# A change to a kernel

A Trainium2 kernel in raw Bass. Each change is traced through the code before it is run; then its result is given, and at the end why.

## The inputs

From the reference program:

~~~python
kernel_name = 'mk_adaln_attn_ffn_d2_seqx_r8_8de148'
~~~

The reference program's inputs, by name, type and shape:

~~~text
x: float32 [16, 128, 128]
cond_1024: float32 [16, 128]
L0_attn_key: float32 [256, 2, 128]
L0_attn_value: float32 [256, 2, 128]
L0_attn_in_proj_weight: float32 [384, 128]
L0_attn_out_weight: float32 [128, 128]
L0_cond2_weight_matrix: float32 [256, 128]
L0_cond2_W_proj: float32 [128, 128]
L0_cond2_b_proj: float32 [128]
L0_ffn_W_fc: float32 [512, 128]
L0_ffn_b_fc: float32 [512]
L0_ffn_A_fc: float32 [16, 128]
L0_ffn_B_fc: float32 [512, 16]
L0_ffn_W_proj: float32 [128, 512]
L0_ffn_b_proj: float32 [128]
L0_ffn_A_proj: float32 [16, 512]
L0_ffn_B_proj: float32 [128, 16]
L1_cond_Wx: float32 [128, 128]
L1_cond_Wh: float32 [128, 128]
L1_cond_b: float32 [128]
L1_attn_w_a: float32 [128, 128]
L1_attn_w_x: float32 [128, 128]
L1_attn_w_out: float32 [128, 64]
L1_attn_mat_v_real: float32 [64, 64]
L1_attn_mat_v_imag: float32 [64, 64]
L1_attn_last_hidden_real: float32 [64]
L1_attn_last_hidden_imag: float32 [64]
L1_cond2_Wxz: float32 [128, 128]
L1_cond2_bxz: float32 [128]
L1_cond2_Whz: float32 [128, 128]
L1_cond2_bhz: float32 [128]
L1_cond2_Wxr: float32 [128, 128]
L1_cond2_bxr: float32 [128]
L1_cond2_Whr: float32 [128, 128]
L1_cond2_bhr: float32 [128]
L1_cond2_Wxh: float32 [128, 128]
L1_cond2_bxh: float32 [128]
L1_cond2_Whh: float32 [128, 128]
L1_cond2_bhh: float32 [128]
L1_cond2_Whq: float32 [128, 128]
L1_cond2_bhq: float32 [128]
L1_ffn_Win: float32 [128, 64]
L1_ffn_bin_: float32 [64]
L1_ffn_W1: float32 [64, 16]
L1_ffn_b1: float32 [64, 16]
L1_ffn_W2: float32 [64, 16]
L1_ffn_b2: float32 [64]
L1_ffn_Wout: float32 [64, 128]
L1_ffn_bout: float32 [128]
~~~

## The kernel

This version passes the check below. Parts that the changes do not touch are left out, as marked.

~~~python
from contextlib import ExitStack
import numpy as np
import concourse.bass as bass
import concourse.mybir as mybir
F32 = mybir.dt.float32
F16 = mybir.dt.float16
BF16 = mybir.dt.bfloat16
I32 = mybir.dt.int32
ACT = mybir.ActivationFunctionType
ALU = mybir.AluOpType
AX = mybir.AxisListType
B, T, D = 16, 128, 128
TOK = B * T
# ... lines 14 to 17 left out
NI = 64
NK = 8
CT = 8
CH = CT * B
NCH = T // CT
TILE = 512
NT = TOK // TILE
HB = B // 2
NEWTON_PER_CHUNK = 3
RSQRT_MAGIC = float(0x5f3759df)
RSQRT_STEPS = 3
QMAX = 127.0
ROUND = 12582912.0
def bc(ap, axis, n):
    v = ap.unsqueeze(axis)
    return v.to_broadcast(list(v.shape[:axis]) + [n] + list(v.shape[axis + 1:]))
def build(nc, d, out):
    with ExitStack() as ctx:
        def sb(name, shape, dt=F32):
            return ctx.enter_context(nc.sbuf_tensor(name, shape, dt))
        def sem(name):
            return ctx.enter_context(nc.semaphore(name))
        psum = ctx.enter_context(nc.psum_tensor("psum", [128, 8, 512], F32))
        bank = [psum[:, i, :] for i in range(8)]
        x_all = sb("x_all", [128, TOK])
        cond = sb("cond", [128, B])
        w_qkv = sb("w_qkv", [128, 3, 128])
        w_o = sb("w_o", [128, 128])
        ident = sb("ident", [128, 128])
        ones = sb("ones", [128, 128])
        kmask = sb("kmask", [128, 8])
        vmask = sb("vmask", [128, 8])
        rep_f = sb("rep_f", [128, CT, 128])
        rep = sb("rep", [128, CT, 128], BF16)
        c2_w = sb("c2_w", [128, 3, 128])
        c2_b = sb("c2_b", [128, 1])
        w_ff = sb("w_ff", [128, 2, F])
        a_ff = sb("a_ff", [R, 128 + F])
# ... lines 56 to 62 stand in the diff
        v_ri = sb("v_ri", [64, 2, 128])
        a_t = sb("a_t", [128, 128])
# ... lines 65 to 71 stand in the diff
        b_in = sb("b_in", [128, 1])
        w1 = sb("w1", [128, NK])
        b1 = sb("b1", [128, NK])
        w2 = sb("w2", [128, NK])
        b2 = sb("b2", [64, 1])
        w_y = sb("w_y", [128, 128])
        b_y = sb("b_y", [128, 1])
# ... lines 79 to 112 left out
        w_eff = sb("w_eff", [128, 2, F])
        u_c2 = sb("u_c2", [128, B])
# ... lines 115 to 120 stand in the diff
        c_lo = sb("c_lo", [128, B], F16)
        r_hi = sb("r_hi", [128, B], F16)
        r_lo = sb("r_lo", [128, B], F16)
        h_rnn = sb("h_rnn", [128, 2, CT, B])
        ax = sb("ax", [128, 2, 2, NI])
        ax2 = sb("ax2", [128, 2, 2, NI])
        mag = sb("mag", [128, 2, NI])
        rsq = sb("rsq", [128, 2, NI])
        rsq_t = sb("rsq_t", [128, 2, NI])
        rsq_u = sb("rsq_u", [128, 2, NI])
        root = sb("root", [128, 2, NI])
        den_a = sb("den_a", [128, NI])
        inv_a = sb("inv_a", [128, NI])
        fac_a = sb("fac_a", [128, NI])
        a4 = sb("a4", [128, NI, 4])
# ... lines 136 to 141 stand in the diff
        vinv_r = sb("vinv_r", [128, 128])
        vinv_i = sb("vinv_i", [128, 128])
        g_out = sb("g_out", [128, 2, 3, 128])
        g_r = sb("g_r", [128, B])
        g_z = sb("g_z", [128, B])
        g_omz = sb("g_omz", [128, B])
        g_zh = sb("g_zh", [128, B])
        g_ht = sb("g_ht", [128, B])
        g_p = sb("g_p", [128, B])
        rh = sb("rh", [128, B])
        rh_hi = sb("rh_hi", [128, B], F16)
        rh_lo = sb("rh_lo", [128, B], F16)
        hg = sb("hg", [128, 2, CT, B])
        hg_hi = sb("hg_hi", [128, B], F16)
        hg_lo = sb("hg_lo", [128, B], F16)
# ... lines 157 to 164 stand in the diff
            sem(n) for n in ("c_prod", "c_sum", "c_max", "c_sub", "c_exp", "c_tot", "c_rec", "c_wts"))
        (w_dve, w_pe, w_act) = (sem(n) for n in ("setup_dve", "setup_pe", "setup_act"))
        (s_qin, s_qkv, s_qpar, s_kbd, s_v1, s_v2, s_vs, s_vrep, s_vbd, s_sc, s_pmax, s_psub, s_exp, s_psum, s_prec,
         s_pt, s_ptb, s_pv, s_att, s_attt, s_attc, s_o, s_res) = (sem(n) for n in (
             "s_qin", "s_qkv", "s_qpar", "s_kbd", "s_v1", "s_v2", "s_vs", "s_vrep", "s_vbd", "s_sc", "s_pmax",
             "s_psub", "s_exp", "s_psum", "s_prec", "s_pt", "s_ptb", "s_pv", "s_att", "s_attt", "s_attc", "s_o",
# ... lines 171 to 178 stand in the diff
             "u_mm", "u_cp", "s_init", "s_m", "s_red", "s_s", "y_mm", "x_1", "v_inv", "v_out"))
# ... lines 180 to 187 stand in the diff
            sp.dma_start(x_all[:, :], d["x"]).then_inc(ld_x, 16)
            sp.dma_start(cond[:, :], d["cond"]).then_inc(ld_x, 16)
            for dst, src in ((w_qkv[:, :, :], "w_qkv"), (w_o[:, :], "w_o"), (ident[:, :], "ident"),
                             (kmask[:, :], "kmask"), (vmask[:, :], "vmask"), (rep_f[:, :, :], "rep")):
                sp.dma_start(dst, d[src]).then_inc(ld_att, 16)
            for dst, src in ((a_t[:, :], "a_t"), (a_n[:, :], "a_n")):
                sp.dma_start(dst, d[src]).then_inc(ld_v, 16)
            for dst, src in ((w_ff[:, :, :], "w_ff"), (a_ff[:, :], "a_ff"), (b_ff[:, :], "b_ff"),
# ... lines 196 to 204 stand in the diff
                sp.dma_start(dst, d[src]).then_inc(ld_l1, 16)
            with sp.Fori(0, NCH // 2) as p:
                sp.wait_ge(q_x, p + 1)
# ... lines 208 to 214 stand in the diff
            pool.memset(q_par[:, :, :, :], 0.0).then_inc(zeros_set, 1)
            pool.memset(pt_par[:, :, :, :], 0.0).then_inc(zeros_set, 1)
            pool.memset(vinv_r[:, :], 0.0).then_inc(zeros_set, 1)
            pool.memset(g_out[:, :, :, :], 0.0).then_inc(zeros_set, 1)
            pool.memset(vinv_i[:, :], 0.0).then_inc(zeros_set, 1)
            pool.memset(s_end[:, :, :], 0.0).then_inc(zeros_set, 1)
            pool.wait_ge(ld_att, ATT_LOADS)
            pool.tensor_copy(rep[:, :, :], rep_f[:, :, :]).then_inc(rep_set, 1)
            pool.wait_ge(ld_rec, 16)
            pool.tensor_copy(w_hi[:, :, :], w_rec[:, :, :]).then_inc(split_w, 1)
# ... lines 225 to 233 stand in the diff
            pe.wait_ge(w_dve, 2)
            pe.matmul(bank[7][:, 0:1], ones[:, :], fro[:, 0:1], start=True, stop=True).then_inc(w_pe, 1)
            for t in range(NT):
# ... lines 237 to 239 left out
                pe.matmul(bank[t % 2][:, :], ones[:, :], prod[:, t, :], start=True, stop=True).then_inc(c_sum, 1)
            pe.wait_ge(ld_att, ATT_LOADS)
            pe.wait_ge(w_dve, 7)
            pe.matmul(bank[6][0:2, 0:128], wmax[:, :], ident[:, :], start=True, stop=True).then_inc(w_pe, 1)
# ... lines 244 to 247 left out
            for k in range(FB):
                mm = pe.matmul(bank[5][:, 128 * k:128 * k + 128], a_ff[:, 128 + 128 * k:256 + 128 * k],
# ... lines 250 to 273 left out
            def attention(c, par, last):
# ... lines 275 to 300 left out
                for h in range(2):
                    mm = pe.transpose(bank[5][:, 128 * h:128 * h + 128], probs[:, 8 * h:8 * h + 8, :], ident[:, :])
# ... lines 303 to 306 left out
                for g in range(4):
                    for h in range(2):
                        for o in range(2):
                            mm = pe.matmul(bank[6][32 * g:32 * g + 32, 64 * h:64 * h + 64],
# ... lines 311 to 329 left out
            for t in range(NT):
# ... lines 331 to 342 left out
                for k in range(FB):
                    pe.wait_ge(f_ge, FB * t + k + 1)
                    mm = pe.matmul(bank[6][:, :], w_eff[:, 1, 128 * k:128 * k + 128], g_ff[:, t % 2, k, :],
                                   start=(k == 0), stop=(k == FB - 1))
                mm.then_inc(f_pr, 1)
# ... lines 348 to 364 stand in the diff
                pe.matmul(ps, w_hi[:, w, :], hi, start=False, stop=False, skip_group_check=True)
                lo_ready()
                pe.matmul(ps, w_lo[:, w, :], lo, start=False, stop=False, skip_group_check=True)
# ... lines 368 to 385 stand in the diff
                        hi, lo = (c_hi, c_lo) if start else (r_hi, r_lo)
# ... lines 387 to 452 stand in the diff
        def _(act):
            for t in range(NT):
                act.wait_ge(c_sub, t + 1)
                act.activation(wts[:, TILE * t:TILE * t + TILE], prod[:, t, :], ACT.Exp,
                               scale=float(D) ** -0.5).then_inc(c_exp, 1)
            act.wait_ge(w_pe, 6)
            act.activation(u_c2[:, :], bank[3][:, 0:B], ACT.Gelu, bias=c2_b[:, 0:1]).then_inc(w_act, 1)
            def newton_ev(n):
                act.wait_ge(n_x, n + 1)
                act.activation(xx[:, :, :], bank[7][:, 128:384], ACT.Copy).then_inc(n_ev, 1)
            def attention(c, par, last):
# ... lines 464 to 468 left out
                for o in range(2):
                    src = bank[5][:, 0:256].rearrange("p (h g o s) -> p h g o s", h=2, g=4, o=2)[:, :, :, o, :]
                    dst = pt_par[:, o, :, :].rearrange("p h (g o s) -> p h g o s", g=4, o=2)[:, :, :, o, :]
# ... lines 472 to 483 left out
            attention(NCH - 1, 1, True)
            for t in range(NT):
                for k in range(FB):
                    act.wait_ge(f_fc, FB * t + k + 1)
                    if t >= 2 and k == 0:
# ... lines 489 to 529 stand in the diff
            dve.wait_ge(ld_v, V_LOADS)
            dve.tensor_tensor(dd[:, :], a_n[:, :], a_n[:, :], ALU.mult).then_inc(w_dve, 1)
            dve.wait_ge(w_dve, 1)
            dve.tensor_reduce(fro[:, 0:1], dd[:, :], AX.X, ALU.add).then_inc(w_dve, 1)
# ... lines 534 to 683 left out
            dve.tensor_copy(vinv_r[0:64, 0:64], xx[0:64, 1, 0:64]).then_inc(v_inv, 1)
            dve.tensor_copy(vinv_r[64:128, 64:128], xx[64:128, 1, 64:128]).then_inc(v_inv, 1)
            dve.tensor_copy(vinv_i[0:64, 0:64], xx[0:64, 1, 64:128]).then_inc(v_inv, 1)
            dve.tensor_scalar(vinv_i[64:128, 64:128], xx[64:128, 1, 0:64], -1.0, None, ALU.mult).then_inc(v_inv, 1)
            dve.wait_ge(ld_l1, L1_LOADS)
            dve.tensor_copy(h0_3[:, 1:3], h0_ri[:, :]).then_inc(h0_set, 1)
            dve.tensor_scalar(h0_3[:, 0:1], h0_ri[:, 1:2], -1.0, None, ALU.mult).then_inc(h0_set, 1)
            dve.wait_ge(o_mm, 1)
            for h in range(2):
                rows = slice(64 * h, 64 * h + 64)
# ... lines 694 to 737 stand in the diff
                dve.wait_ge(a_fac, c1 + 1)
                dve.tensor_tensor(a4[:, :, 0:4:3], bc(ax[:, 0, 0, :], 2, 2), bc(fac_a[:, :], 2, 2), ALU.mult)
# ... lines 740 to 777 stand in the diff
                        dve.tensor_tensor(rh_hi[:, :], g_r[:, :], before, ALU.mult).then_inc(g_rh16, 1)
                        dve.tensor_tensor(rh[:, :], g_r[:, :], before, ALU.mult).then_inc(g_rh, 1)
                        dve.wait_ge(g_rh, n + 1)
                        dve.tensor_tensor(rh_lo[:, :], rh[:, :], rh_hi[:, :], ALU.subtract).then_inc(g_rlo, 1)
                        dve.wait_ge(g_zs, n + 1)
# ... lines 783 to 810 stand in the diff
                        dve.tensor_tensor(g_p[:, :], g_omz[:, :], g_ht[:, :], ALU.mult).then_inc(g_ps, 1)
# ... lines 812 to 852 stand in the diff
    from concourse.bass_utils import run_bass_kernel_spmd
    a = {k: np.asarray(v) for k, v in inputs.items()}
    cat, col = np.concatenate, lambda v: v.reshape(-1, 1)
    v_re, v_im = a["L1_attn_mat_v_real"], a["L1_attn_mat_v_imag"]
    w_a, w_x = (a[n].reshape(NI, 2, D).transpose(2, 1, 0) for n in ("L1_attn_w_a", "L1_attn_w_x"))
# ... lines 858 to 862 left out
    arrays = {
# ... lines 864 to 873 left out
        "w_ff": np.stack([a["L0_ffn_W_fc"].T, a["L0_ffn_W_proj"].T.reshape(FB, 128, D).transpose(1, 0, 2).reshape(128, F)], 1),
        "a_ff": cat([a["L0_ffn_A_fc"], a["L0_ffn_A_proj"]], 1),
        "b_ff": cat([a["L0_ffn_B_fc"].T, a["L0_ffn_B_proj"].T], 1),
        "bias_ff": cat([a["L0_ffn_b_fc"].reshape(FB, 128).T, col(a["L0_ffn_b_proj"])], 1),
        "c2_w": np.stack([a["L0_cond2_W_proj"], a["L0_cond2_weight_matrix"][:D], a["L0_cond2_weight_matrix"][D:]], 1),
# ... lines 879 to 891 stand in the diff
        "b_in": twice(col(a["L1_ffn_bin_"])),
        "w1": pairs(a["L1_ffn_W1"]),
        "b1": pairs(a["L1_ffn_b1"]),
        "w2": pairs(a["L1_ffn_W2"]),
        "b2": col(a["L1_ffn_b2"]),
# ... lines 897 to 907 left out
~~~

## The check

Each version is built for the chip and then run in the instruction-level simulator with its race detector on. The run must end, and the outputs must be finite and agree with the reference within bounds. A version can fail by a data race, a semaphore race, a deadlock, NaN or inf, wrong values, a read of memory that it has not written, or a refusal by the build. The simulator fills memory that was never written with NaN and refuses most reads of bytes that still belong to an earlier tile. The race detector takes semaphore waits and drains, with what follows from them, as order. Queue order serves between TensorE's matmuls and transposes, except in the row-tile case below; on another engine it does not order a compute instruction's write after an earlier compute instruction's read, whatever the distance. It also counts as data races, when nothing orders them, two engines on one PSUM bank and 32-partition quadrant, reads included; two matmuls from different row tiles of one tiling mode into one bank and quadrant; and two Pool instructions in which different Q7 cores both read or both write the same 16 partitions, the cores being counted from each operand's start partition. A wait on an engine's compute instruction covers its earlier compute instructions. Most reads of SBUF or PSUM bytes last written under another tensor's name are refused, padding included.

## Change 1, to the kernel above

~~~diff
--- before.py
+++ after.py
@@ -56,7 +56,6 @@
         b_ff = sb("b_ff", [R, F + 128])
         bias_ff = sb("bias_ff", [128, FB + 1])
         w_rnn = sb("w_rnn", [128, 128])
-        b_rnn = sb("b_rnn", [1, 128])
         w_rec = sb("w_rec", [128, 4, 128])
         w_ax = sb("w_ax", [128, 4, NI])
         w_out2 = sb("w_out2", [128, 128])
@@ -65,7 +64,7 @@
         a_n = sb("a_n", [128, 128])
         h0_ri = sb("h0_ri", [128, 2])
         w_gx = sb("w_gx", [128, 3, 128])
-        b_gx = sb("b_gx", [2, 3, 128])
+        b_in4 = sb("b_in4", [2, 4, 128])
         w_q = sb("w_q", [128, 128])
         b_q = sb("b_q", [128, 1])
         w_in = sb("w_in", [128, 128])
@@ -115,6 +114,9 @@
         u_pr = sb("u_pr", [128, B])
         logits = sb("logits", [128, 2, TILE])
         g_ff = sb("g_ff", [128, 2, FB, TILE])
+        b_s = sb("b_s", [2, 3, 4, 128], BF16)
+        b_r1 = sb("b_r1", [2, 4, 128])
+        ones_b = sb("ones_b", [2, 128], BF16)
         w_hi = sb("w_hi", [128, 4, 128], F16)
         w_lo = sb("w_lo", [128, 4, 128], F16)
         c_hi = sb("c_hi", [128, B], F16)
@@ -136,6 +138,7 @@
         xc = sb("xc", [128, 2, 3, CT + 1, HB])
         h0_3 = sb("h0_3", [128, 3])
         m3 = sb("m3", [128, NI, 2, 3])
+        u_first = sb("u_first", [128, HB, 2])
         s_w = sb("s_w", [128, HB, 2])
         s_end = sb("s_end", [128, HB, 2])
         s_all = sb("s_all", [128, 2, NI])
@@ -157,8 +160,8 @@
         y_g = sb("y_g", [128, 2 * CH])
         s_ff = sb("s_ff", [128, 2 * CH])
         relu = sb("relu", [128, NK, 2 * CH])
-        w2y = sb("w2y", [128, NK, 128])
-        o_bias = sb("o_bias", [128, 1])
+        w2_d = sb("w2_d", [128, NK, 64])
+        g_s = sb("g_s", [64, 2 * CH])
         ld_x, ld_att, ld_ff, ld_v, ld_rec, ld_l1 = (sem(n) for n in ("ld_x", "ld_att", "ld_ff", "ld_v", "ld_rec", "ld_l1"))
         zeros_set, rep_set, q_setup, h0_set, s_div = (sem(n) for n in ("zeros_set", "rep_set", "q_setup", "h0_set", "s_div"))
         (c_prod, c_sum, c_max, c_sub, c_exp, c_tot, c_rec, c_wts) = (
@@ -171,8 +174,8 @@
              "s_res"))
         (n_t, n_d, n_x, n_ev) = (sem(n) for n in ("n_t", "n_d", "n_x", "n_ev"))
         (f_lg, f_lgc, f_fc, f_ge, f_pr, f_x) = (sem(n) for n in ("f_lg", "f_lgc", "f_fc", "f_ge", "f_pr", "f_x"))
-        (split_w, split_c, r_mm, r_h16, r_h, r_low) = (
-            sem(n) for n in ("split_w", "split_c", "r_mm", "r_h16", "r_h", "r_low"))
+        (split_w, split_b, split_c, r_mm, r_h16, r_h, r_low) = (
+            sem(n) for n in ("split_w", "split_b", "split_c", "r_mm", "r_h16", "r_h", "r_low"))
         (a_mm, a_cp, a_sq, a_mag, a_y, a_yy, a_myy, a_den, a_inv, a_root, a_fac, a_a4, a_xc, a_roll, a_xn, u_mm, u_cp, s_init, s_m, s_red, s_s,
          y_mm, x_1, v_inv, v_out) = (sem(n) for n in (
              "a_mm", "a_cp", "a_sq", "a_mag", "a_y", "a_yy", "a_myy", "a_den", "a_inv", "a_root", "a_fac", "a_a4", "a_xc", "a_roll", "a_xn",
@@ -180,8 +183,8 @@
         (g_rmm, g_zmm, g_cmm, g_rs, g_zs, g_oz, g_hs, g_rh16, g_rh, g_rlo, g_zhs, g_ps, g_h16, g_h, g_hlo) = (
             sem(n) for n in ("g_rmm", "g_zmm", "g_cmm", "g_rs", "g_zs", "g_oz", "g_hs", "g_rh16", "g_rh", "g_rlo",
                              "g_zhs", "g_ps", "g_h16", "g_h", "g_hlo"))
-        (y_pe, y_cp, i_mm, i_cp, q_re, q_mm, q_x, w2_set, o_set, o_mm, o_cp, stored) = (sem(n) for n in (
-            "y_pe", "y_cp", "i_mm", "i_cp", "q_re", "q_mm", "q_x", "w2_set", "o_set", "o_mm", "o_cp", "stored"))
+        (y_pe, y_cp, i_mm, i_cp, q_re, q_mm, q_x, w2_set, o_mm, g_mm, g_cp, stored) = (sem(n) for n in (
+            "y_pe", "y_cp", "i_mm", "i_cp", "q_re", "q_mm", "q_x", "w2_set", "o_mm", "g_mm", "g_cp", "stored"))
         block = ctx.enter_context(nc.Block())
         @block.sync
         def _(sp):
@@ -196,9 +199,9 @@
                              (bias_ff[:, :], "bias_ff"), (c2_w[:, :, :], "c2_w"), (c2_b[:, :], "c2_b")):
                 sp.dma_start(dst, d[src]).then_inc(ld_ff, 16)
             sp.dma_start(w_rec[:, :, :], d["w_rec"]).then_inc(ld_rec, 16)
-            for dst, src in ((w_rnn[:, :], "w_rnn"), (b_rnn[:, :], "b_rnn"), (w_ax[:, :, :], "w_ax"),
+            for dst, src in ((w_rnn[:, :], "w_rnn"), (w_ax[:, :, :], "w_ax"),
                              (w_out2[:, :], "w_out2"), (v_ri[:, :, :], "v_ri"), (h0_ri[:, :], "h0_ri"),
-                             (w_gx[:, :, :], "w_gx"), (b_gx[:, :, :], "b_gx"), (w_q[:, :], "w_q"),
+                             (w_gx[:, :, :], "w_gx"), (b_in4[:, :, :], "b_in4"), (w_q[:, :], "w_q"),
                              (b_q[:, :], "b_q"), (w_in[:, :], "w_in"), (b_in[:, :], "b_in"), (w1[:, :], "w1"),
                              (b1[:, :], "b1"), (w2[:, :], "w2"), (b2[:, :], "b2"), (w_y[:, :], "w_y"),
                              (b_y[:, :], "b_y")):
@@ -208,7 +211,7 @@
                 sp.dma_start(out[:, bass.ds(p * 2 * CH, 2 * CH)],
                              x_all[:, bass.ds(p * 2 * CH, 2 * CH)]).then_inc(stored, 16)
             sp.wait_ge(stored, 16 * (NCH // 2))
-        ATT_LOADS, FF_LOADS, V_LOADS, L1_LOADS = 16 * 6, 16 * 6, 16 * 2, 16 * 18
+        ATT_LOADS, FF_LOADS, V_LOADS, L1_LOADS = 16 * 6, 16 * 6, 16 * 2, 16 * 17
         @block.gpsimd
         def _(pool):
             pool.memset(ones[:, :], 1.0).then_inc(zeros_set, 1)
@@ -225,9 +228,26 @@
             pool.wait_ge(split_w, 1)
             pool.tensor_tensor(w_lo[:, :, :], w_rec[:, :, :], w_hi[:, :, :], ALU.subtract).then_inc(split_w, 1)
             pool.wait_ge(ld_l1, L1_LOADS)
-            for k in range(NK):
-                pool.tensor_scalar(w2y[:, k, :], w_y[:, :], w2[:, k:k + 1], None, ALU.mult).then_inc(w2_set, 1)
+            pool.wait_ge(split_w, 2)
+            for i, half in enumerate((slice(0, 64), slice(64, 128))):
+                if i:
+                    pool.wait_ge(w2_set, 1)
+                pool.tensor_tensor(w2_d[half, :, :], bc(ident[half, half], 1, NK), bc(w2[half, :], 2, 64),
+                                   ALU.mult).then_inc(w2_set, 1)
+            pool.wait_ge(w2_set, 2)
+            pool.memset(ones_b[:, :], 1.0).then_inc(split_b, 1)
+            pool.tensor_copy(b_s[:, 0, :, :], b_in4[:, :, :]).then_inc(split_b, 1)
+            pool.wait_ge(split_b, 2)
+            pool.tensor_tensor(b_r1[:, :, :], b_in4[:, :, :], b_s[:, 0, :, :], ALU.subtract).then_inc(split_b, 1)
+            pool.wait_ge(split_b, 3)
+            pool.tensor_copy(b_s[:, 1, :, :], b_r1[:, :, :]).then_inc(split_b, 1)
+            pool.wait_ge(split_b, 4)
+            pool.tensor_tensor(b_s[:, 2, :, :], b_r1[:, :, :], b_s[:, 1, :, :], ALU.subtract).then_inc(split_b, 1)
         ZEROS = 7
+        FFN_AT = ({0: (1,), 1: (2,), 2: (3, 4), 3: (5, 6), 4: (7,)}, {5: (0,)})
+        RELU_AT = ({0: (5,), 1: (6,), 3: (7,)}, {4: (0,), 5: (1, 2), 6: (3, 4)})
+        def gate(w, par):
+            return bank[2 * par + w % 2][:, CH * (w // 2):CH * (w // 2) + CH]
         @block.tensor
         def _(pe):
             pe.wait_ge(zeros_set, ZEROS)
@@ -348,17 +368,26 @@
             pe.wait_ge(ld_l1, L1_LOADS)
             pe.wait_ge(f_x, NT)
             for k in range(2):
-                pe.matmul(bank[7][:, 128 * k:128 * k + 128], v_ri[:, k, :], w_out2[0:64, :],
-                          start=True, stop=True)
-            pe.matmul(bank[7][:, 256:257], w_y[0:64, :], b2[:, :], start=True, stop=True).then_inc(o_mm, 1)
+                mm = pe.matmul(bank[7][:, 128 * k:128 * k + 128], v_ri[:, k, :], w_out2[0:64, :],
+                               start=True, stop=True)
+            mm.then_inc(o_mm, 1)
             pe.wait_ge(split_w, 2)
-            pe.wait_ge(w2_set, NK)
+            pe.wait_ge(split_b, 5)
+            pe.wait_ge(w2_set, 2)
             pe.wait_ge(split_c, 2)
+            pe.wait_ge(v_out, 6)
+            def bias(ps, w, first):
+                for part in range(3):
+                    pe.matmul(ps, b_s[:, part, w, :], ones_b[:, :], start=(first and part == 0), stop=False,
+                              skip_group_check=True)
             def rnn_in(k, par):
-                pe.matmul(bank[5][:, CH * par:CH * par + CH], w_rnn[:, :], x_all[:, bass.ds(k * CH, CH)],
-                          start=True, stop=False, skip_group_check=True)
-                pe.matmul(bank[5][:, CH * par:CH * par + CH], b_rnn[:, :], ones[0:1, :], start=False, stop=False,
+                ps = bank[5][:, CH * par:CH * par + CH]
+                bias(ps, 3, True)
+                pe.matmul(ps, w_rnn[:, :], x_all[:, bass.ds(k * CH, CH)], start=False, stop=False,
                           skip_group_check=True)
+            def gate_x(w, par, c):
+                pe.matmul(gate(w, par), w_gx[:, w, :], x_all[:, bass.ds(c * CH, CH)], start=False,
+                          stop=False, skip_group_check=True)
             def four(ps, w, hi, lo, hi_ready, lo_ready, done):
                 hi_ready()
                 pe.matmul(ps, w_lo[:, w, :], hi, start=False, stop=False, skip_group_check=True)
@@ -368,18 +397,42 @@
                 pe.matmul(ps, w_hi[:, w, :], lo, start=False, stop=True, skip_group_check=True).then_inc(done, 1)
             def nothing():
                 pass
-            def tick(k, par, rnn, scan, gru, y_, ffn, pair):
-                c1, c2, c3 = k - 1, k - 2, k - 3
+            def scan_ax(par, parts):
+                for i in parts:
+                    h, w = i // 4, i % 4
+                    mm = pe.matmul(bank[4][64 * h:64 * h + 64, NI * w:NI * w + NI], w_ax[:, w, :],
+                                   h_rnn[:, par, :, HB * h:HB * h + HB], start=True, stop=True)
+                    if i == 7:
+                        mm.then_inc(a_mm, 1)
+            def scan_y(par, parts):
+                for i in parts:
+                    h, w = i // 3, i % 3
+                    ps = bank[6][:, 0:CH].rearrange("p (t b) -> p t b", b=B)[:, :, HB * h:HB * h + HB]
+                    rhs = s_all[:, w, :] if w < 2 else xc[:, par, 1, 1:CT + 1, :]
+                    mm = pe.matmul(ps, g_out[:, h, w, :], rhs, start=(i == 0), stop=(i == 5),
+                                   skip_group_check=True)
+                    if i == 5:
+                        mm.then_inc(y_mm, 1)
+            def ffn_g(pair, kks):
+                for kk in kks:
+                    pe.wait_ge(q_re, NK * pair + kk + 1)
+                    mm = pe.matmul(bank[7][0:64, 0:2 * CH], w2_d[:, kk, :], relu[:, kk, :],
+                                   start=(kk == 0), stop=(kk == NK - 1))
+                    if kk == NK - 1:
+                        mm.then_inc(g_mm, 1)
+            def tick(k, par, rnn, front, scan, gru, y_, ffn, pair):
+                c1, c2, c3, c4 = k - 1, k - 2, k - 3, k - 4
+                odd = 1 - par
                 for j in range(CT):
                     if gru:
-                        n = CT * c2 + j
-                        start = isinstance(c2, int) and c2 == 0 and j == 0
-                        cols = slice(CH * par + B * j, CH * par + B * j + B)
+                        n = CT * c3 + j
+                        start = isinstance(c3, int) and c3 == 0 and j == 0
+                        cols = slice(B * j, B * j + B)
                         hi, lo = (c_hi, c_lo) if start else (hg_hi, hg_lo)
-                        four(bank[0][:, cols], 1, hi[:, :], lo[:, :],
+                        four(gate(0, odd)[:, cols], 1, hi[:, :], lo[:, :],
                              nothing if start else lambda: pe.wait_ge(g_h16, n),
                              nothing if start else lambda: pe.wait_ge(g_hlo, n), g_rmm)
-                        four(bank[1][:, cols], 2, hi[:, :], lo[:, :], nothing, nothing, g_zmm)
+                        four(gate(1, odd)[:, cols], 2, hi[:, :], lo[:, :], nothing, nothing, g_zmm)
                     if rnn:
                         m = CT * k + j
                         start = isinstance(k, int) and k == 0 and j == 0
@@ -387,66 +440,66 @@
                         four(bank[5][:, CH * par + B * j:CH * par + B * j + B], 0, hi[:, :], lo[:, :],
                              nothing if start else lambda: pe.wait_ge(r_h16, m),
                              nothing if start else lambda: pe.wait_ge(r_low, m), r_mm)
-                    if gru:
-                        four(bank[2 + par][:, cols], 3, rh_hi[:, :], rh_lo[:, :],
-                             lambda: pe.wait_ge(g_rh16, n + 1), lambda: pe.wait_ge(g_rlo, n + 1), g_cmm)
-                    if scan and j == 0:
+                    if front and j == 0:
                         pe.wait_ge(r_h, CT * c1 + CT)
-                        for h in range(2):
-                            for w in range(4):
-                                mm = pe.matmul(bank[4][64 * h:64 * h + 64, NI * w:NI * w + NI], w_ax[:, w, :],
-                                               h_rnn[:, 1 - par, :, HB * h:HB * h + HB], start=True, stop=True)
-                        mm.then_inc(a_mm, 1)
-                    if y_ and j == 1:
-                        pe.wait_ge(g_h, CT * c3 + CT)
-                        half = 1 - par
-                        pe.matmul(bank[6][:, CH * half:CH * half + CH], w_q[:, :], hg[:, half, :, :],
+                        if not (isinstance(c1, int) and c1 == 0):
+                            pe.wait_ge(u_cp, c1)
+                        scan_ax(odd, (0, 1))
+                    if front and j == 1:
+                        scan_ax(odd, (4, 5))
+                    if y_ and j == 2:
+                        pe.wait_ge(g_h, CT * c4 + CT)
+                        pe.matmul(bank[6][:, CH * par:CH * par + CH], w_q[:, :], hg[:, par, :, :],
                                   start=True, stop=True).then_inc(y_pe, 1)
                     if scan and j == 3:
-                        if isinstance(c1, int) and c1 == 0:
-                            pe.wait_ge(v_inv, 4)
+                        bias(gate(0, par), 0, True)
+                        bias(gate(1, par), 1, True)
+                        bias(gate(2, par), 2, False)
+                    if scan and j == 4:
+                        pe.wait_ge(s_s, c2 + 1)
+                        if y_:
+                            pe.wait_ge(y_cp, c4 + 1)
+                        scan_y(par, (0, 1))
+                    if scan and j == 5:
+                        scan_y(par, (4, 5))
+                    if scan and j == 6:
+                        pe.wait_ge(x_1, c2 + 1)
+                        gate_x(0, par, c2)
+                    if front and j == 7:
+                        pe.wait_ge(a_xc, c1 + 1)
+                        pe.wait_ge(a_roll, c1 + 1)
+                        pe.matmul(bank[4][:, 256:384], vinv_r[:, :], xc[:, odd, 1:3, 0:CT, :],
+                                  start=True, stop=False)
+                    if gru:
+                        four(gate(2, odd)[:, cols], 3, rh_hi[:, :], rh_lo[:, :],
+                             lambda: pe.wait_ge(g_rh16, n + 1), lambda: pe.wait_ge(g_rlo, n + 1), g_cmm)
+                    if front and j == 0:
+                        scan_ax(odd, (2, 3))
+                    if front and j == 1:
+                        scan_ax(odd, (6, 7))
+                    if scan and j == 4:
+                        scan_y(par, (2, 3))
+                    if scan and j == 6:
+                        gate_x(1, par, c2)
+                        gate_x(2, par, c2)
+                    if ffn and par == 1 and j == 3:
+                        pe.wait_ge(y_cp, c4 + 1)
+                        if isinstance(pair, int) and pair > 0:
+                            pe.wait_ge(q_x, pair)
+                        pe.matmul(bank[7][:, 256:512], w_in[:, :], y_g[:, :], start=True, stop=True).then_inc(i_mm, 1)
+                    if ffn:
+                        ffn_g(pair, FFN_AT[par].get(j, ()))
+                    if ffn and par == 0 and j == 5:
+                        pe.wait_ge(g_cp, pair + 1)
+                        pe.matmul(bank[7][:, 256:512], w_y[0:64, :], g_s[:, :], start=True, stop=True).then_inc(q_mm, 1)
+                    if front and j == 7:
                         pe.wait_ge(a_xn, c1 + 1)
-                        x_ri = xc[:, 1 - par, 1:3, 0:CT, :]
-                        x_nr = xc[:, 1 - par, 0:2, 0:CT, :]
-                        pe.matmul(bank[4][:, 256:384], vinv_r[:, :], x_ri, start=True, stop=False)
-                        pe.matmul(bank[4][:, 256:384], vinv_i[:, :], x_nr, start=False, stop=True).then_inc(u_mm, 1)
-                    if ffn and par == 0 and j == 2:
-                        pe.wait_ge(y_cp, c3 + 1)
-                        pe.matmul(bank[6][:, 256:512], w_in[:, :], y_g[:, :], start=True, stop=True).then_inc(i_mm, 1)
-                    if ffn and (par == 0 and j >= 4 or par == 1 and j < 4):
-                        kk = j - 4 if par == 0 else j + 4
-                        pe.wait_ge(q_re, NK * pair + kk + 1)
-                        mm = pe.matmul(bank[7][:, 0:2 * CH], w2y[:, kk, :], relu[:, kk, :],
-                                       start=(kk == 0), stop=(kk == NK - 1))
-                        if kk == NK - 1:
-                            mm.then_inc(q_mm, 1)
-                    if scan and j == 6:
-                        pe.wait_ge(s_s, c1 + 1)
-                        if y_:
-                            pe.wait_ge(y_cp, c3 + 1)
-                        if isinstance(c1, int) and c1 == 0:
-                            pe.wait_ge(v_out, 6)
-                        for h in range(2):
-                            ps = bank[6][:, 0:CH].rearrange("p (t b) -> p t b", b=B)[:, :, HB * h:HB * h + HB]
-                            for w in range(3):
-                                rhs = s_all[:, w, :] if w < 2 else xc[:, 1 - par, 1, 1:CT + 1, :]
-                                mm = pe.matmul(ps, g_out[:, h, w, :], rhs, start=(h == 0 and w == 0),
-                                               stop=(h == 1 and w == 2), skip_group_check=True)
-                        mm.then_inc(y_mm, 1)
-                    if j == CT - 1 and rnn is True and not (isinstance(k, int) and k == NCH - 1):
-                        pe.wait_ge(r_h, CT * k + CT)
-                        rnn_in(k + 1, 1 - par)
-                    if scan and j == CT - 1:
-                        pe.wait_ge(x_1, c1 + 1)
-                        if gru:
-                            pe.wait_ge(g_oz, CT * c2 + CT)
-                        at = slice(CH * (1 - par), CH * (1 - par) + CH)
-                        for w, at_bank in ((0, 0), (1, 1), (2, 3 - par)):
-                            ps = bank[at_bank][:, at]
-                            pe.matmul(ps, w_gx[:, w, :], x_all[:, bass.ds(c1 * CH, CH)], start=True,
-                                      stop=False, skip_group_check=True)
-                            pe.matmul(ps, b_gx[:, w, :], ones[0:2, :], start=False, stop=False,
-                                      skip_group_check=True)
+                        pe.matmul(bank[4][:, 256:384], vinv_i[:, :], xc[:, odd, 0:2, 0:CT, :],
+                                  start=False, stop=True).then_inc(u_mm, 1)
+                    if j == 7 and rnn is True and not (isinstance(k, int) and k == NCH - 1):
+                        pe.wait_ge(r_h16, CT * k + CT)
+                        rnn_in(k + 1, odd)
+            pe.wait_ge(v_inv, 4)
             rnn_in(0, 0)
             run_ticks(pe, tick)
         @block.scalar
@@ -489,41 +542,72 @@
                         act.wait_ge(f_pr, t - 1)
                     act.activation(g_ff[:, t % 2, k, :], bank[2 + k][:, :], ACT.Gelu,
                                    bias=bias_ff[:, k:k + 1]).then_inc(f_ge, 1)
-            def tick(k, par, rnn, scan, gru, y_, ffn, pair):
-                c1, c2, c3 = k - 1, k - 2, k - 3
+            act.wait_ge(ld_l1, L1_LOADS)
+            act.wait_ge(h0_set, 2)
+            def square_step(c1, i):
+                act.wait_ge(a_y, (RSQRT_STEPS + 1) * c1 + i + 1)
+                act.activation(rsq_t[:, :, :], rsq[:, :, :], ACT.Square).then_inc(a_yy, 1)
+            def tick(k, par, rnn, front, scan, gru, y_, ffn, pair):
+                c1, c2, c3, c4 = k - 1, k - 2, k - 3, k - 4
+                odd = 1 - par
                 for j in range(CT):
+                    cols = slice(B * j, B * j + B)
                     if gru:
-                        n = CT * c2 + j
-                        cols = slice(CH * par + B * j, CH * par + B * j + B)
+                        n = CT * c3 + j
                         act.wait_ge(g_rmm, n + 1)
-                        act.activation(g_r[:, :], bank[0][:, cols], ACT.Sigmoid).then_inc(g_rs, 1)
+                        act.activation(g_r[:, :], gate(0, odd)[:, cols], ACT.Sigmoid).then_inc(g_rs, 1)
                         act.wait_ge(g_zmm, n + 1)
-                        act.activation(g_z[:, :], bank[1][:, cols], ACT.Sigmoid).then_inc(g_zs, 1)
-                        act.activation(g_omz[:, :], bank[1][:, cols], ACT.Sigmoid,
+                        act.activation(g_z[:, :], gate(1, odd)[:, cols], ACT.Sigmoid).then_inc(g_zs, 1)
+                        act.activation(g_omz[:, :], gate(1, odd)[:, cols], ACT.Sigmoid,
                                        scale=-1.0).then_inc(g_oz, 1)
                     if rnn:
                         m = CT * k + j
                         act.wait_ge(r_mm, m + 1)
                         ps = bank[5][:, CH * par + B * j:CH * par + B * j + B]
                         act.activation(h_rnn[:, par, j, :], ps, ACT.Tanh).then_inc(r_h, 1)
+                        act.activation(r_hi[:, :], ps, ACT.Tanh).then_inc(r_h16, 1)
+                    if ffn and par == 0 and j == 5:
+                        act.wait_ge(g_mm, pair + 1)
+                        act.activation(g_s[:, :], bank[7][0:64, 0:2 * CH], ACT.Identity,
+                                       bias=b2[:, 0:1]).then_inc(g_cp, 1)
+                    if front and j in (4, 5, 6):
+                        square_step(c1, j - 4)
+                    if front and j == 7:
+                        roll = xc[:, odd, :, 0, :]
+                        if isinstance(c1, int) and c1 == 0:
+                            act.activation(roll, h0_3[:, :].unsqueeze(2).to_broadcast([128, 3, HB]),
+                                           ACT.Copy).then_inc(a_roll, 1)
+                        else:
+                            act.activation(roll, xc[:, par, :, CT, :], ACT.Copy).then_inc(a_roll, 1)
+                        act.wait_ge(a_xc, c1 + 1)
+                        act.activation(xc[:, odd, 0, 1:CT + 1, :], xc[:, odd, 2, 1:CT + 1, :], ACT.Copy,
+                                       scale=-1.0).then_inc(a_xn, 1)
                     if gru:
                         act.wait_ge(g_cmm, n + 1)
-                        act.activation(g_ht[:, :], bank[2 + par][:, cols], ACT.Tanh).then_inc(g_hs, 1)
-                    if scan and j == 0:
+                        act.activation(g_ht[:, :], gate(2, odd)[:, cols], ACT.Tanh).then_inc(g_hs, 1)
+                    if front and j == 1:
                         act.wait_ge(a_mm, c1 + 1)
                         act.activation(ax2[:, :, :, :], bank[4][:, 0:256], ACT.Square).then_inc(a_sq, 1)
+                    if front and j == 2:
                         act.activation(ax[:, :, :, :], bank[4][:, 0:256], ACT.Copy).then_inc(a_cp, 1)
-                    if y_ and j == 1:
-                        half = 1 - par
-                        act.wait_ge(y_pe, c3 + 1)
-                        act.activation(y_g[:, CH * half:CH * half + CH], bank[6][:, CH * half:CH * half + CH],
+                    if y_ and j == 2:
+                        act.wait_ge(y_pe, c4 + 1)
+                        act.activation(y_g[:, CH * par:CH * par + CH], bank[6][:, CH * par:CH * par + CH],
                                        ACT.Identity, bias=b_q[:, 0:1]).then_inc(y_cp, 1)
-                    if ffn and (par == 0 and j >= 4 or par == 1 and j < 4):
-                        kk = j - 4 if par == 0 else j + 4
-                        if kk == 0:
-                            act.wait_ge(i_cp, pair + 1)
-                        act.activation(relu[:, kk, :], s_ff[:, :], ACT.Relu, bias=b1[:, kk:kk + 1],
-                                       scale=w1[:, kk:kk + 1]).then_inc(q_re, 1)
+                    if front and j == 7:
+                        act.wait_ge(u_mm, c1 + 1)
+                        u = bank[4][:, 256:384].rearrange("p (c n) -> p n c", c=2)
+                        act.activation(u_first[:, :, :], u[:, 0:HB, :], ACT.Copy)
+                        act.activation(m3[:, 0:NI - HB, :, 2], u[:, HB:NI, :], ACT.Copy).then_inc(u_cp, 1)
+                    if ffn and par == 1 and j == 4:
+                        act.wait_ge(i_mm, pair + 1)
+                        act.activation(s_ff[:, :], bank[7][:, 256:512], ACT.Identity,
+                                       bias=b_in[:, 0:1]).then_inc(i_cp, 1)
+                        act.wait_ge(i_cp, pair + 1)
+                    if ffn:
+                        for kk in RELU_AT[par].get(j, ()):
+                            act.activation(relu[:, kk, :], s_ff[:, :], ACT.Relu, bias=b1[:, kk:kk + 1],
+                                           scale=w1[:, kk:kk + 1]).then_inc(q_re, 1)
             run_ticks(act, tick)
         @block.vector
         def _(dve):
@@ -694,44 +778,33 @@
                 dve.tensor_copy(g_out[rows, h, 0, :], bank[7][rows, 0:128]).then_inc(v_out, 1)
                 dve.tensor_scalar(g_out[rows, h, 1, :], bank[7][rows, 128:256], -1.0, None, ALU.mult).then_inc(v_out, 1)
                 dve.tensor_copy(g_out[rows, h, 2, :], w_out2[rows, :]).then_inc(v_out, 1)
-            dve.tensor_tensor(o_bias[:, :], bank[7][:, 256:257], b_y[:, :], ALU.add).then_inc(o_set, 1)
-            dve.wait_ge(h0_set, 2)
-            dve.wait_ge(o_set, 1)
-            def rsqrt_guess(c1):
+            def magnitude(c1):
                 dve.wait_ge(a_sq, c1 + 1)
                 dve.tensor_tensor(mag[:, :, :], ax2[:, :, 0, :], ax2[:, :, 1, :], ALU.add).then_inc(a_mag, 1)
+            def rsqrt_guess(c1):
                 dve.wait_ge(a_mag, c1 + 1)
                 dve.tensor_scalar(rsq[:, :, :].bitcast(I32), mag[:, :, :].bitcast(I32), -0.5, RSQRT_MAGIC,
                                   ALU.mult, ALU.add).then_inc(a_y, 1)
-            def rsqrt_step(c1, i):
-                n = RSQRT_STEPS * c1 + i
-                dve.wait_ge(a_y, (RSQRT_STEPS + 1) * c1 + i + 1)
-                dve.tensor_tensor(rsq_t[:, :, :], rsq[:, :, :], rsq[:, :, :], ALU.mult).then_inc(a_yy, 1)
-                dve.wait_ge(a_yy, n + 1)
+            def rsqrt_u(c1, i):
+                dve.wait_ge(a_yy, RSQRT_STEPS * c1 + i + 1)
                 dve.scalar_tensor_tensor(rsq_u[:, :, :], rsq_t[:, :, :], -0.5, mag[:, :, :],
                                          ALU.mult, ALU.mult).then_inc(a_myy, 1)
-                dve.wait_ge(a_myy, n + 1)
+            def rsqrt_y(c1, i):
+                dve.wait_ge(a_myy, RSQRT_STEPS * c1 + i + 1)
                 dve.scalar_tensor_tensor(rsq[:, :, :], rsq_u[:, :, :], 1.5, rsq[:, :, :],
                                          ALU.add, ALU.mult).then_inc(a_y, 1)
-            def scan_inputs(c1, par, first):
-                roll = xc[:, par, :, 0, :]
-                if first:
-                    dve.tensor_copy(roll, h0_3[:, :].unsqueeze(2).to_broadcast([128, 3, HB])).then_inc(a_roll, 1)
-                else:
-                    dve.tensor_copy(roll, xc[:, 1 - par, :, CT, :]).then_inc(a_roll, 1)
+            def scan_inputs(c1, par):
                 dve.wait_ge(a_y, (RSQRT_STEPS + 1) * (c1 + 1))
                 dve.tensor_tensor(root[:, :, :], mag[:, :, :], rsq[:, :, :], ALU.mult).then_inc(a_root, 1)
                 dve.wait_ge(a_root, c1 + 1)
                 dve.wait_ge(a_cp, c1 + 1)
                 dve.tensor_tensor(xc[:, par, 1:3, 1:CT + 1, :].rearrange("p c t b -> p c (t b)"), ax[:, 1, :, :],
                                   bc(root[:, 1, :], 1, 2), ALU.mult).then_inc(a_xc, 1)
-                dve.wait_ge(a_xc, c1 + 1)
-                dve.tensor_scalar(xc[:, par, 0, 1:CT + 1, :], xc[:, par, 2, 1:CT + 1, :], -1.0, None,
-                                  ALU.mult).then_inc(a_xn, 1)
-            def gate_factor(c1):
+            def a_inverse(c1):
                 dve.tensor_scalar(den_a[:, :], mag[:, 0, :], 1.0, None, ALU.add).then_inc(a_den, 1)
                 dve.wait_ge(a_den, c1 + 1)
                 dve.reciprocal(inv_a[:, :], den_a[:, :]).then_inc(a_inv, 1)
+            def gate_factor(c1):
                 dve.wait_ge(a_inv, c1 + 1)
                 dve.tensor_tensor(fac_a[:, :], root[:, 0, :], inv_a[:, :], ALU.mult).then_inc(a_fac, 1)
             def a_quads(c1):
@@ -740,38 +813,34 @@
                 dve.tensor_tensor(a4[:, :, 2], ax[:, 0, 1, :], fac_a[:, :], ALU.mult)
                 dve.scalar_tensor_tensor(a4[:, :, 1], ax[:, 0, 1, :], -1.0, fac_a[:, :],
                                          ALU.mult, ALU.mult).then_inc(a_a4, 1)
-            def scan_start(c1):
-                dve.wait_ge(u_mm, c1 + 1)
-                u = bank[4][:, 256:384].rearrange("p (c n) -> p c n", c=2)
-                dve.tensor_tensor(s_w[:, :, :], s_end[:, :, :], u[:, :, 0:HB].rearrange("p c b -> p b c"),
-                                  ALU.add).then_inc(s_init, 1)
-                dve.tensor_copy(m3[:, 0:NI - HB, :, 2].rearrange("p n c -> p c n"), u[:, :, HB:NI]).then_inc(u_cp, 1)
-                dve.wait_ge(s_init, c1 + 1)
-                dve.wait_ge(a_a4, c1 + 1)
-            def scan_step(c1, j):
-                n = CT * c1 + j
-                if j >= 1:
-                    dve.wait_ge(s_red, n)
-                at = slice(HB * j, HB * j + HB)
+            def scan_start(c2):
+                dve.wait_ge(u_cp, c2 + 1)
+                dve.tensor_tensor(s_w[:, :, :], s_end[:, :, :], u_first[:, :, :], ALU.add).then_inc(s_init, 1)
+                dve.wait_ge(s_init, c2 + 1)
+                dve.wait_ge(a_a4, c2 + 1)
+            def scan_mul(c2, i):
+                if i >= 1:
+                    dve.wait_ge(s_red, CT * c2 + i)
+                at = slice(HB * i, HB * i + HB)
                 dve.tensor_tensor(m3[:, at, :, 0:2], a4[:, at, :].rearrange("p b (c k) -> p b c k", c=2),
                                   bc(s_w[:, :, :], 2, 2), ALU.mult).then_inc(s_m, 1)
-                dve.wait_ge(s_m, n + 1)
-                if j < CT - 1:
-                    if j == 0:
-                        dve.wait_ge(u_cp, c1 + 1)
+            def scan_sum(c2, i):
+                dve.wait_ge(s_m, CT * c2 + i + 1)
+                at = slice(HB * i, HB * i + HB)
+                if i < CT - 1:
                     dve.tensor_reduce(s_w[:, :, :], m3[:, at, :, :], AX.X, ALU.add).then_inc(s_red, 1)
                 else:
                     dve.tensor_reduce(s_end[:, :, :], m3[:, at, :, 0:2], AX.X, ALU.add).then_inc(s_red, 1)
                     dve.tensor_tensor(s_all[:, :, :].rearrange("p c n -> p n c"), m3[:, :, :, 0], m3[:, :, :, 1],
                                       ALU.add).then_inc(s_s, 1)
-                    dve.wait_ge(s_red, n + 1)
-            def tick(k, par, rnn, scan, gru, y_, ffn, pair):
-                c1, c2, c3 = k - 1, k - 2, k - 3
+            def tick(k, par, rnn, front, scan, gru, y_, ffn, pair):
+                c1, c2, c3, c4 = k - 1, k - 2, k - 3, k - 4
+                odd = 1 - par
                 for j in range(CT):
                     if gru:
-                        n = CT * c2 + j
-                        start = isinstance(c2, int) and c2 == 0 and j == 0
-                        before = cond[:, :] if start else hg[:, par, j - 1, :] if j else hg[:, 1 - par, CT - 1, :]
+                        n = CT * c3 + j
+                        start = isinstance(c3, int) and c3 == 0 and j == 0
+                        before = cond[:, :] if start else hg[:, odd, j - 1, :] if j else hg[:, par, CT - 1, :]
                         dve.wait_ge(g_rs, n + 1)
                         if not start:
                             dve.wait_ge(g_h, n)
@@ -783,28 +852,16 @@
                         dve.tensor_tensor(g_zh[:, :], g_z[:, :], before, ALU.mult).then_inc(g_zhs, 1)
                     if rnn:
                         m = CT * k + j
-                        dve.wait_ge(r_h, m + 1)
-                        dve.tensor_copy(r_hi[:, :], h_rnn[:, par, j, :]).then_inc(r_h16, 1)
                         dve.wait_ge(r_h16, m + 1)
                         dve.tensor_tensor(r_lo[:, :], h_rnn[:, par, j, :], r_hi[:, :], ALU.subtract).then_inc(r_low, 1)
-                    if scan:
-                        if j == 1:
-                            rsqrt_step(c1, 0)
-                        if j == 2:
-                            rsqrt_step(c1, 2)
-                        if j == 3:
-                            gate_factor(c1)
-                        if j in (4, 5):
-                            if j == 4:
-                                scan_start(c1)
-                            scan_step(c1, 3 * j - 12)
-                        if j == 6:
-                            scan_step(c1, 6)
-                            scan_step(c1, 7)
-                        if j == 7:
-                            dve.wait_ge(y_mm, c1 + 1)
-                            x1 = x_all[:, bass.ds(c1 * CH, CH)]
-                            dve.tensor_tensor(x1, bank[6][:, 0:CH], x1, ALU.add).then_inc(x_1, 1)
+                    if scan and j == 0:
+                        scan_start(c2)
+                    if scan and j < 4:
+                        scan_mul(c2, 2 * j)
+                    if front and j in (4, 5, 6):
+                        rsqrt_u(c1, j - 4)
+                    if front and j == 7:
+                        gate_factor(c1)
                     if gru:
                         dve.wait_ge(g_hs, n + 1)
                         dve.wait_ge(g_oz, n + 1)
@@ -812,41 +869,46 @@
                         dve.wait_ge(g_ps, n + 1)
                         dve.wait_ge(g_zhs, n + 1)
                         dve.tensor_tensor(hg_hi[:, :], g_p[:, :], g_zh[:, :], ALU.add).then_inc(g_h16, 1)
-                        dve.tensor_tensor(hg[:, par, j, :], g_p[:, :], g_zh[:, :], ALU.add).then_inc(g_h, 1)
+                        dve.tensor_tensor(hg[:, odd, j, :], g_p[:, :], g_zh[:, :], ALU.add).then_inc(g_h, 1)
                         dve.wait_ge(g_h, n + 1)
-                        dve.tensor_tensor(hg_lo[:, :], hg[:, par, j, :], hg_hi[:, :], ALU.subtract).then_inc(g_hlo, 1)
-                    if scan:
-                        if j == 0:
-                            rsqrt_guess(c1)
-                        if j == 1:
-                            rsqrt_step(c1, 1)
-                        if j == 2:
-                            scan_inputs(c1, 1 - par, isinstance(c1, int) and c1 == 0)
-                        if j == 3:
-                            a_quads(c1)
-                        if j in (4, 5):
-                            scan_step(c1, 3 * j - 11)
-                            scan_step(c1, 3 * j - 10)
-                    if ffn and par == 0 and j == 2:
-                        dve.wait_ge(i_mm, pair + 1)
-                        dve.tensor_scalar(s_ff[:, :], bank[6][:, 256:512], b_in[:, 0:1], None,
-                                          ALU.add).then_inc(i_cp, 1)
-                    if ffn and par == 1 and j == 4:
+                        dve.tensor_tensor(hg_lo[:, :], hg[:, odd, j, :], hg_hi[:, :], ALU.subtract).then_inc(g_hlo, 1)
+                    if scan and j < 4:
+                        scan_sum(c2, 2 * j)
+                        scan_mul(c2, 2 * j + 1)
+                    if front and j == 2:
+                        magnitude(c1)
+                    if front and j == 3:
+                        rsqrt_guess(c1)
+                    if scan and j < 4:
+                        scan_sum(c2, 2 * j + 1)
+                    if scan and j == 5:
+                        dve.wait_ge(y_mm, c2 + 1)
+                        x1 = x_all[:, bass.ds(c2 * CH, CH)]
+                        dve.tensor_tensor(x1, bank[6][:, 0:CH], x1, ALU.add).then_inc(x_1, 1)
+                    if front and j in (4, 5, 6):
+                        rsqrt_y(c1, j - 4)
+                    if front and j == 4:
+                        a_inverse(c1)
+                    if front and j == 6:
+                        scan_inputs(c1, odd)
+                    if front and j == 7:
+                        a_quads(c1)
+                    if ffn and par == 0 and j == 6:
                         dve.wait_ge(q_mm, pair + 1)
                         at = bass.ds(pair * 2 * CH, 2 * CH)
-                        dve.scalar_tensor_tensor(x_all[:, at], bank[7][:, 0:2 * CH], o_bias[:, 0:1], x_all[:, at],
+                        dve.scalar_tensor_tensor(x_all[:, at], bank[7][:, 256:512], b_y[:, 0:1], x_all[:, at],
                                                  ALU.add, ALU.add).then_inc(q_x, 1)
             run_ticks(dve, tick)
 def run_ticks(eng, tick):
     def one(k):
-        tick(k, k % 2, k < NCH, 1 <= k <= NCH, 2 <= k <= NCH + 1, 3 <= k <= NCH + 2,
-             4 <= k <= NCH + 3, k // 2 - 2)
-    for k in range(4):
+        tick(k, k % 2, k < NCH, 1 <= k <= NCH, 2 <= k <= NCH + 1, 3 <= k <= NCH + 2, 4 <= k <= NCH + 3,
+             5 <= k <= NCH + 4, (k - 5) // 2)
+    for k in range(5):
         one(k)
-    with eng.Fori(2, NCH // 2 - 1) as i:
-        tick(2 * i, 0, True, True, True, True, True, i - 2)
-        tick(2 * i + 1, 1, True, True, True, True, True, i - 2)
-    for k in range(NCH - 2, NCH + 4):
+    with eng.Fori(0, NCH // 2 - 3) as i:
+        tick(2 * i + 5, 1, True, True, True, True, True, True, i)
+        tick(2 * i + 6, 0, True, True, True, True, True, True, i)
+    for k in range(NCH - 1, NCH + 5):
         one(k)
 def kernel(**inputs):
     import concourse.bacc as bacc
@@ -879,13 +941,13 @@
         "c2_b": col(a["L0_cond2_b_proj"]),
         "w_rec": np.stack([a["L1_cond_Wh"], a["L1_cond2_Whr"].T, a["L1_cond2_Whz"].T, a["L1_cond2_Whh"].T], 1),
         "w_rnn": a["L1_cond_Wx"],
-        "b_rnn": a["L1_cond_b"].reshape(1, D),
         "w_ax": cat([w_a, w_x], 1),
         "w_out2": twice(a["L1_attn_w_out"].T),
         "v_ri": np.stack([cat([v_re, v_re], 1), cat([v_im, v_im], 1)], 1),
         "h0_ri": twice(np.stack([a["L1_attn_last_hidden_real"], a["L1_attn_last_hidden_imag"]], 1)),
         "w_gx": np.stack([a["L1_cond2_Wxr"].T, a["L1_cond2_Wxz"].T, a["L1_cond2_Wxh"].T], 1),
-        "b_gx": np.stack([np.stack([a["L1_cond2_b" + s + g] for g in "rzh"]) for s in "xh"]),
+        "b_in4": np.stack([np.stack([a["L1_cond2_b" + s + g] for g in "rzh"] + [last])
+                           for s, last in (("x", a["L1_cond_b"]), ("h", np.zeros(D, f32)))]),
         "w_q": a["L1_cond2_Whq"].T,
         "b_q": col(a["L1_cond2_bhq"]),
         "w_in": cat([a["L1_ffn_Win"], a["L1_ffn_Win"]], 1),
~~~

### Trace

1. Hunks in order.
- `b_rnn`, `b_gx` go; `b_in4` [2,4,128] comes.
- `b_s` (bf16, three parts), `b_r1`, `ones_b`, `u_first`, `w2_d`, `g_s` come; `w2y`, `o_bias` go.
- Semaphores: `split_b`, `g_mm`, `g_cp` come; `o_set`, `o_cp` go. `L1_LOADS` becomes 16*17.
- Pool: `w2_d` in two halves, bias split. `gate()` remaps gate banks 0..3.
- PE: new `bias`, `rnn_in`, `gate_x`, `scan_ax`, `scan_y`, `ffn_g`, one more pipeline stage, moved `v_inv`/`v_out` waits.
- ACT: takes over the fp16 `r_hi`, `rsq_t` squares, roll, negation, u copies, `s_ff`, `g_s`.
- DVE: split rsqrt and scan helpers, scan one tick later.
- `run_ticks`: 5 prologue ticks, loop of ticks 5..14, epilogue 15..20. Host array `b_in4`.

2. Loads. The list is `w_rnn, w_ax, w_out2, v_ri, h0_ri, w_gx, b_in4, w_q, b_q, w_in, b_in, w1, b1, w2, b2, w_y, b_y`: 17, matching 16*17. Added SBUF is about 10.5 KB against 6.1 KB removed; small.

3. Pool. Does `w2_d` cross cores? The second half starts at partition 64, so its core 0 serves 64..79, written by core 4 in other instructions. `split_w>=2`, `w2_set>=1` and `w2_set>=2` separate each pair. `ident` is covered by the earlier `ld_att`. The split has five increments: memset 1, copy 2, subtract 3, copy 4, subtract 5; each dependent instruction waits for its input, and PE waits `split_b>=5`. Shapes are [64,8,64] on all sides. The three bf16 parts restore about 24 bits, and row 1 of slot 3 is zeros, so `bias(ps, 3, True)` adds `L1_cond_b`.

4. Gate banks. par 0 uses banks 0,1 and par 1 banks 2,3; gates 0 and 2 share a bank. Only `bias(gate(0, par), 0, True)` and the gate 1 bias carry start. The Trainium skill's PSUM page says start clears the bits of the whole bank over the written quadrants, so gate 2's first part overwrites and later ones add; no start follows in that bank before use. Can tick k's bias at j==3 meet ACT reads of the same bank from tick k-1? PE has passed `g_h16>=CT*c3`, which DVE raises after `g_hs` and `g_oz`. During tick k ACT reads only `gate(.., odd)`. Within a step, gate 2 waits `g_rh16`, which follows ACT's `g_r` read of that bank; the next step's gate 0 waits `g_h16`. Closed.

5. Bank 5. `rnn_in(k+1, odd)` clears bits for both halves, but the tick's last `four` precedes it, so nothing accumulates there later. `r_h16>=CT*k+CT` is raised by ACT's second Tanh, so both reads are over. `r_hi` is rewritten only after `r_mm>=m+1`, and PE had waited `r_low>=m`, so DVE's read of the old `r_hi` is finished too.

6. Bank 4. `scan_ax` order is 0,1,2,3,4,5,6,7, with `a_mm` on 7. Its writes follow `u_cp>=c1`, raised by the second of ACT's two u copies. ACT reads at j=1 and j=2; the j=7 `vinv_r` matmul waits `a_xc`, behind which DVE waited `a_cp`. `vinv_i` waits `a_xn` and closes the group; matmuls between go to other banks.

7. Bank 6. `y` at j=2, ACT reads it, `scan_y` at j=4 waits `y_cp>=c4+1`. `scan_y` runs (0,1),(2,3),(4,5); i=0 starts, and i=3 finds clear bits in the other columns. DVE reads at j=5 and PE waits `x_1` at j=6, before the next tick's `y`. At tick 19, without gru, `g_h>=128` covers ACT's tick-18 read, since DVE's last step followed a later `g_hs`.

8. Bank 7. Pair 0: `i_mm` at tick 5 j=3, kk 0 at j=5, kk 1..7 at tick 6 j=0..4, `q_mm` at j=5. No start falls between kk 0 and kk 7. Relus: 0 at tick 5 j=4, 1,2 at j=5, 3,4 at j=6, then 5, 6, 7 at tick 6 j=0,1,3; each precedes its `q_re` wait.
Does `if isinstance(pair, int) and pair > 0` lose the wait in the loop, where pair is not an int? At tick 2i+5 j=3 PE has passed `g_h16>=CT*c3+3`, raised by DVE in that tick's j=2, after the tick 2i+4 j=6 read of bank 7. A wait covers DVE's earlier instructions. Ticks 15, 17, 19 use ints 5, 6, 7 and wait explicitly. Closed.

9. Loop bounds. NCH is 16; `Fori(0, 5)` gives ticks 5..14, the epilogue 15..20. Tick 14 issues `rnn_in(15, 1)`, tick 15 skips it. The last `q_x` comes at tick 20, the eighth, as the store loop needs.

10. DVE scan. The trailing `dve.wait_ge(s_red, n + 1)` is removed. Is `s_end` read stale by the next `scan_start`? The `s_all` instruction after it raises `s_s`; PE waits it before `scan_y`, and DVE waits `y_mm>=c2+1` at j=5. The `s_end` write is therefore complete. The same wait orders `a_quads` at j=7 after the scan's reads of `a4`. ACT's `m3` column 2 write at j=7 waits `u_mm`, after PE's `x_1` wait, so the reductions of j=0..3 are done. Index check: block i of column 2 holds u of block i+1, which `scan_sum` adds for the next step; `u_first` supplies block 0.

11. Rsqrt across engines. `a_y` goes up 4 per chunk, `a_yy` and `a_myy` 3. ACT's square i waits 4c1+i+1; DVE `rsqrt_u` waits 3c1+i+1. Guess at DVE j=3, square at ACT j=4, `rsqrt_y` after the gru part at j=4, next square at j=5: no cycle. `rsq_t` is rewritten only after an `a_y` that follows its reader. `mag` is last read before `a_den` and `a_root`, both waited.

12. `xc`. ACT's roll reads slot par, index CT: component 0 is its own earlier write, complete because it waited `u_mm`, whose PE side waited `a_xn`; the others are behind `a_xc`. DVE's write of slot odd at j=6 follows `u_cp>=c2+1` and so the previous roll's read, and `y_mm` covers `scan_y`. For c1=0, `h0_set>=2` guards `h0_3`. `ax` rewritten at tick 2 j=2, before gru runs, is ordered after tick 1's `a_quads` by `r_low` through PE and `r_mm`.

13. Circular waits at j=7. PE waits `a_xc` (DVE j=6) and `a_roll` (ACT j=7, before its `g_cmm` wait); ACT needs only `g_rmm`, `g_zmm`, `r_mm`, issued earlier. `a_xn` also precedes ACT's `g_cmm`, and PE waits it after gate 2. At par 0 j=5 ACT waits `g_mm` from PE j=4; PE waits `g_cp` later. At setup PE raises `o_mm` before waiting `v_out`. No cycle.

14. Operands. `g_s` and `b2` both span 64 partitions, matching `bank[7][0:64]`; `w_y[0:64]` takes K=64. DVE's final step has one PSUM input. The sum of w2-weighted pairs, plus b2, through `w_y`, plus `b_y`, equals the old `w2y` and `o_bias` form. The hidden lines mostly supply earlier stages, whose `f_x>=NT` wait is printed.

15. Weighing. No fault remains. The riskiest access is the loop's `i_mm` write to bank 7 without `q_x`, closed by `pe.wait_ge(g_h16, n)`; next is the removed `s_red` wait, closed by `dve.wait_ge(y_mm, c2 + 1)`. The forecast is a pass.

Verdict before the run: it passes the check (chance of passing: 85 in 100).

### Result

The version passed the check.

## Why change 1 passed

A near version failed with a data race:

~~~text
PsumBankConflict: PSUM bank conflict (core 0): PE WRITE(psum) and the earlier Activation READ(psum) both use PSUM bank 5, partitions 0-31, and nothing orders them: the earlier instruction is Activation instruction #135 and engine PE is only synchronized with Activation instructions through #134.
Prior Instruction I-2948 : ACT Activation out=[dt.float32@h_rnn_set:[[256, 128], [1, 16]]] in=[dt.float32@psum_set+2560:[[4096, 128], [1, 16]], 0, 1, 0] func=ActivationFunctionType.Tanh  update:S[r_h]++1
[cut]
~~~

From that version to this one:

~~~diff
--- before.py
+++ after.py
@@ -498,5 +498,5 @@
                                   start=False, stop=True).then_inc(u_mm, 1)
                     if j == 7 and rnn is True and not (isinstance(k, int) and k == NCH - 1):
-                        pe.wait_ge(r_h, CT * k + CT)
+                        pe.wait_ge(r_h16, CT * k + CT)
                         rnn_in(k + 1, odd)
             pe.wait_ge(v_inv, 4)
@@ -565,6 +565,6 @@
                         act.wait_ge(r_mm, m + 1)
                         ps = bank[5][:, CH * par + B * j:CH * par + B * j + B]
+                        act.activation(h_rnn[:, par, j, :], ps, ACT.Tanh).then_inc(r_h, 1)
                         act.activation(r_hi[:, :], ps, ACT.Tanh).then_inc(r_h16, 1)
-                        act.activation(h_rnn[:, par, j, :], ps, ACT.Tanh).then_inc(r_h, 1)
                     if ffn and par == 0 and j == 5:
                         act.wait_ge(g_mm, pair + 1)
@@ -853,5 +853,5 @@
                     if rnn:
                         m = CT * k + j
-                        dve.wait_ge(r_h, m + 1)
+                        dve.wait_ge(r_h16, m + 1)
                         dve.tensor_tensor(r_lo[:, :], h_rnn[:, par, j, :], r_hi[:, :], ALU.subtract).then_inc(r_low, 1)
                     if scan and j == 0:
~~~

The weakest place is the recurrence in bank 5. Two ACT Tanhs read the same `ps` in each step, and the next step's first matmul writes that bank after `pe.wait_ge(r_h16, m)`. In ticks 0 to 2, before `gru` runs, no other wait covers those reads ahead of the write at j=1 to 7; from tick 3 the `g_h16` wait covers them there too, because DVE raises it after `g_hs`, which ACT raises after both Tanhs. What keeps it right is the order on ACT: the Tanh into `h_rnn[:, par, j, :]` comes first, and the Tanh into `r_hi` with `then_inc(r_h16, 1)` second. The check states that a wait on an engine's compute instruction covers its earlier compute instructions, so `r_h16` covers both reads.

In the near version `r_hi` came first. `r_h16` then left the `h_rnn` read open, and in ticks 0 to 2, at j=1 to 7, only `r_low`, waited after the two `hi` matmuls, covered it. The message fits: the open read is the Tanh that updates `r_h`, Activation instruction #135 on bank 5, with PE synchronized through #134. The PE write is not named. It is likely the matmul behind `hi_ready()` in `four`, because `rnn_in` waited `r_h`, then the later semaphore.

The swap moves the completion signal, so the `rnn_in` and DVE waits move to `r_h16` with it. That two engines may not share a PSUM bank and quadrant when nothing orders them is stated by the check and by the Trainium skill's PSUM page.

On a chip. No chip run of this version is shown, and a pass in the simulator leaves that open.

The trace in hindsight. The forecast was right. Step 5 came nearest: "`r_h16>=CT*k+CT` is raised by ACT's second Tanh, so both reads are over." That is the protecting fact, but it was applied to `rnn_in` only. The write behind `pe.wait_ge(r_h16, m)` in each step was not tested for bank 5, and step 15 ranked bank 7 and the removed `s_red` wait as the risks instead. Recounted: 17 loads, loop ticks 5 to 14, and 10,560 bytes added against 6,148 removed. Step 14 leans on left-out earlier stages and says so. The pass settles the doubts on the bank 7 write without `q_x` and on `s_end`, for the simulator only.

To carry over. When one engine reads a PSUM bank twice and another engine's write waits on one of those reads, check that the wait names the semaphore of the later read, or that another wait covers that read, at each write into the bank.
